# A change to a kernel

A Trainium2 kernel in raw Bass. Each change is traced through the code before it is run; then its result is given, and at the end why.

## The inputs

The reference program's inputs, by name, type and shape:

~~~text
x: float32 [4, 128, 64, 64]
L0_conv_norm_w: float32 [128]
L0_conv_norm_b: float32 [128]
L0_conv_qkv_w: float32 [384, 128]
L0_conv_qkv_b: float32 [384]
L0_conv_proj_w: float32 [128, 128]
L0_conv_proj_b: float32 [128]
L1_conv_feat_s: float32 [4, 128, 64, 64]
L1_conv_W_off: float32 [128, 256, 1, 1]
L1_conv_W_om: float32 [216, 128, 3, 3]
L1_conv_b_om: float32 [216]
L1_conv_W_dcn: float32 [128, 128, 3, 3]
L1_conv_b_dcn: float32 [128]
~~~

## The kernel

This version passes the check below.

~~~python
import numpy as np
import concourse.bass as bass
from concourse import mybir
from contextlib import ExitStack
B, C, HEIGHT, WIDTH = 4, 128, 64, 64
N = HEIGHT * WIDTH
HEADS = 4
HD = C // HEADS
GN_GROUP = 4
GROUPS, TAPS = 8, 9
GC = C // GROUPS
SAMPLES = GROUPS * TAPS
QB = 512
SUB = QB // 128
STEPS_B = N // QB
STEPS = B * STEPS_B
KT = N // 128
PADW = WIDTH + 2
TABLE_TILES = -(-((HEIGHT + 1) * PADW) // 128)
TABLE_ROWS = TABLE_TILES * 128
FEAT_ROWS = TABLE_ROWS + PADW + 2
CORNERS = (0, 1, PADW, PADW + 1)
PATCH = len(CORNERS) * GC
OMC = 3 * SAMPLES
EPS = 1e-5
SCALE = float(HD) ** -0.5
ROUND = 12582912.0
USE_GN = 2
USE_K = N // 1024
USE_V = KT // 8
USES_KV = USE_GN + USE_K + USE_V
USE_Q = 1
USE_MAX = SUB * HEADS * (N // 1024)
USE_M = 2
USE_S = KT * 2
USES_ATT = USE_Q + USE_MAX + USE_M + USE_S + 1
PART_ROWS = ((0, 1, 0, 1), (2, 0))
QPART_ROWS = ((0, 0, 1, 1), (0, 2))
USES_OM = SUB // 2
STEP_COLS = SUB + 1
assert USES_KV % 2 == 0 and USES_ATT % 2 == 0 and USES_OM % 2 == 0
DVE_KV, DVE_ATT, DVE_OM, DVE_POINTS = 14, 10, 2, 12
def build(nc, x, fs, fpad, wq, wk, wv, wproj, woff, wom, wdcn, cols, bv, bom, ident, grp,
          base, steps, g8, out):
    f32, bf16, i32 = mybir.dt.float32, mybir.dt.bfloat16, mybir.dt.int32
    ACT, ALU, AX = mybir.ActivationFunctionType, mybir.AluOpType, mybir.AxisListType
    patches = [nc.dram_tensor(f"patches{b}", (TABLE_ROWS * GROUPS, PATCH), f32, kind="Internal").ap() for b in range(B)]
    k_parts = nc.dram_tensor("k_parts", (3, C, N), bf16, kind="Internal").ap()
    q_parts = nc.dram_tensor("q_parts", (3, C, QB), bf16, kind="Internal").ap()
    with ExitStack() as ctx:
        def sb(name, shape, dt=f32):
            return ctx.enter_context(nc.sbuf_tensor(name, shape, dt))
        def ps(name, shape):
            return ctx.enter_context(nc.psum_tensor(name, shape, f32))
        def sem(name):
            return ctx.enter_context(nc.semaphore(name))
        wq_s, wk_s = sb("wq_s", [128, C]), sb("wk_s", [128, C])
        wv_s, wproj_s, woff_s = sb("wv_s", [128, C]), sb("wproj_s", [128, C]), sb("woff_s", [128, 2, C])
        wom_s, wdcn_s = sb("wom_s", [128, TAPS, OMC]), sb("wdcn_s", [128, TAPS, C])
        cols_s = sb("cols_s", [128, 6])
        norm_w, norm_b, proj_b, dcn_b = (cols_s[:, i:i + 1] for i in range(4))
        q_bias, k_bias = cols_s[:, 4:5], cols_s[:, 5:6]
        bv_s, bom_s = sb("bv_s", [128, C]), sb("bom_s", [128, OMC])
        ident_s, ident_b, grp_s = sb("ident_s", [128, 128]), sb("ident_b", [128, 128], bf16), sb("grp_s", [128, 128])
        base_s, g8_s = sb("base_s", [128, 2 * SAMPLES]), sb("g8_s", [128, SAMPLES])
        steps_s = sb("steps_s", [128, STEPS + 1, STEP_COLS])
        ones_s = sb("ones_s", [128, HD])
        k1 = sb("k1", [128, HEADS, N], bf16)
        k2 = sb("k2", [67, HEADS, N], bf16)
        v = sb("v", [128, KT, C])
        v_bytes = v[:, :, :].rearrange("p k c -> p (k c)")
        k_made = v_bytes[:, 0:1536].bitcast(bf16).rearrange("p (a n) -> p a n", a=3)
        k_rest = v_bytes[:, 1536:2560]
        p = sb("p", [128, 4, 2, QB])
        xb = p[:, :, :, :].rearrange("p a b n -> p (a b n)")
        q_made = xb[:, 0:768].bitcast(bf16).rearrange("p (a n) -> p a n", a=3)
        q_rest = xb[:, 1024:1536]
        q1 = sb("q1", [128, HEADS, QB], bf16)
        q2 = sb("q2", [67, HEADS, QB], bf16)
        xs, fs_s, shared = sb("xs", [128, QB]), sb("fs_s", [128, QB]), sb("shared", [128, QB])
        xn = on = ofs = shared
        mx = sb("mx", [128, SUB * HEADS, 4])
        nm = sb("nm", [128, SUB * HEADS])
        m3 = sb("m3", [128, SUB * HEADS, 3], bf16)
        feat_new, feat_mid, feat_old = sb("feat_new", [128, QB]), sb("feat_mid", [128, QB]), sb("feat_old", [128, QB])
        gn = sb("gn", [128, 16])
        mean_c, stat2, mean_g, var_g = gn[:, 0:2], gn[:, 2:3], gn[:, 3:4], gn[:, 4:5]
        std_g, dif, gain, shift = gn[:, 5:6], gn[:, 6:7], gn[:, 7:8], gn[:, 8:9]
        bns = sb("bns", [128, STEPS_B, 6])
        patch_in, patch_out = sb("patch_in", [128, 2, 4, C]), sb("patch_out", [128, GROUPS, 4, GC])
        win = sb("win", [128, 3, 10, WIDTH])
        om = sb("om", [128, SUB, OMC])
        pos, flo = sb("pos", [128, 2 * SAMPLES]), sb("flo", [128, 2 * SAMPLES])
        tmp = sb("tmp", [128, 2 * SAMPLES])
        lu = sb("lu", [128, 2, SAMPLES, 2])
        idx = sb("idx", [128, SUB, SAMPLES], i32)
        w4 = sb("w4", [128, SUB, SAMPLES, 4])
        g = sb("g", [128, 2, SAMPLES, PATCH])
        val = sb("val", [128, SAMPLES * GC])
        vt = sb("vt", [128, TAPS, 128])
        rl = sb("rl", [128, 128])
        carrier = sb("carrier", [128, 2])
        ring = [ps(f"ring{i}", [128, 2, 512]) for i in range(2)]
        ps_o, ps_l = ps("ps_o", [128, 512]), ps("ps_l", [128, 512])
        ps_x = [ps(f"ps_x{i}", [128, 512]) for i in range(2)]
        consts_loaded, act_setup, dve_setup = sem("consts_loaded"), sem("act_setup"), sem("dve_setup")
        x_loaded, patch_copied, patch_stored = sem("x_loaded"), sem("patch_copied"), sem("patch_stored")
        patch_loaded = [sem("patch_loaded0"), sem("patch_loaded1")]
        gn_stats, std_ready, xn_ready = sem("gn_stats"), sem("std_ready"), sem("xn_ready")
        k_high, k_spilled, k_loaded = sem("k_high"), sem("k_spilled"), sem("k_loaded")
        q_spilled, q_loaded, projected, feat_ready = sem("q_spilled"), sem("q_loaded"), sem("projected"), sem("feat_ready")
        ring_full, ring_free = sem("ring_full"), [sem("ring_free0"), sem("ring_free1")]
        tile_loaded, xn_tile, q_high = sem("tile_loaded"), sem("xn_tile"), sem("q_high")
        max_ready = sem("max_ready")
        p_full, p_used, o_ready = sem("p_full"), sem("p_used"), sem("o_ready")
        win_ready, exp_ready = sem("win_ready"), sem("exp_ready")
        idx_ready = [sem(f"idx_ready{t}") for t in range(SUB)]
        gathered = [sem(f"gathered{t}") for t in range(SUB)]
        val_ready = sem("val_ready")
        x_full, x_free = sem("x_full"), sem("x_free")
        relu_used, out_stored = sem("relu_used"), sem("out_stored")
        dve_kv, dve_att, dve_om, dve_points = sem("dve_kv"), sem("dve_att"), sem("dve_om"), sem("dve_points")
        dve_sample, dve_feats = sem("dve_sample"), sem("dve_feats")
        carrier_set, carried = sem("carrier_set"), sem("carried")
        block = ctx.enter_context(nc.Block())
        const_loads = [(wq_s, wq), (wk_s, wk), (wv_s, wv), (wproj_s, wproj),
                       (woff_s, woff), (wom_s, wom), (wdcn_s, wdcn), (cols_s, cols), (bv_s, bv), (bom_s, bom),
                       (ident_s, ident), (grp_s, grp), (base_s, base), (steps_s, steps), (g8_s, g8)]
        Q_LOADS = len(QPART_ROWS[0]) + len(QPART_ROWS[1])
        K_LOADS = USE_K * (len(PART_ROWS[0]) + len(PART_ROWS[1]))
        CONSTS = 16 * len(const_loads)
        CUTS = (0, KT // 3, 2 * KT // 3, KT)
        def positive(value):
            return not isinstance(value, int) or value > 0
        def before_kv(b, k):
            oms = 0 if isinstance(b, int) and b == 0 else b * STEPS_B - 1
            return b * (USES_KV // 2 + STEPS_B * USES_ATT // 2) + oms * (USES_OM // 2) + k // 2
        def before_att(s, b, k):
            oms = 0 if isinstance(s, int) and s == 0 else s - 1
            return s * (USES_ATT // 2) + b * (USES_KV // 2) + USES_KV // 2 + oms * (USES_OM // 2) + k // 2
        def before_om(s, b, k):
            atts = STEPS * (USES_ATT // 2) if isinstance(s, int) and s == STEPS else s * (USES_ATT // 2) + USES_ATT // 2
            return atts + b * (USES_KV // 2) + USES_KV // 2 + (s - 1) * (USES_OM // 2) + k // 2
        def wait_slot_free(eng, before, k):
            if positive(before):
                eng.wait_ge(ring_free[k % 2], before)
        def wait_slot_read(eng, before, k):
            eng.wait_ge(ring_free[k % 2], before + 1)
        def wait_slot_full(eng, before, k):
            eng.wait_ge(ring_full, before * 2 + (k % 2 + 1))
        class InOrder:
            def __init__(self, eng, semaphore, first):
                self.eng, self.sem, self.first, self.n = eng, semaphore, first, 0
            def __call__(self, instruction):
                instruction.then_inc(self.sem, 1)
                self.n += 1
                self.eng.wait_ge(self.sem, self.first + self.n)
        def does(s):
            if not isinstance(s, int):
                return True, True, True, True, True
            return s < STEPS, 1 <= s <= STEPS, 2 <= s <= STEPS + 1, 3 <= s, 1 <= s <= STEPS + 1
        def walk(eng, prepare, step):
            prepare(0)
            for s in range(4):
                step(s, 0)
            with eng.Fori(4, STEPS_B) as s:
                step(s, 0)
            with eng.Fori(1, B) as b:
                prepare(b)
                with eng.Fori(0, STEPS_B) as i:
                    step(b * STEPS_B + i, b)
            for s in range(STEPS, STEPS + 3):
                step(s, B - 1)
        @block.sync
        def _(sp):
            for dst, src in const_loads:
                sp.dma_start(dst[:], src).then_inc(consts_loaded, 16)
            def prepare(b):
                if positive(b):
                    sp.wait_ge(p_used, b * (STEPS_B * KT))
                sp.dma_start(xb.rearrange("p (s n) -> p s n", s=STEPS_B),
                             x[bass.ds(b * STEPS_B, STEPS_B), :, :].rearrange("s c n -> c s n")).then_inc(x_loaded, 16)
                for c in range(USE_K):
                    u, n = USE_GN + c, slice(c * 1024, (c + 1) * 1024)
                    wait_slot_read(sp, before_kv(b, u), u)
                    sp.dma_start(k_parts[:, :, n].rearrange("a c n -> c a n"), k_made).then_inc(k_spilled, 16)
                    sp.wait_ge(k_spilled, b * (16 * USE_K) + 16 * (c + 1))
                    for dst, parts in zip((k1, k2), PART_ROWS):
                        for r, part in enumerate(parts):
                            sp.dma_start(dst[r * HD:(r + 1) * HD, :, n],
                                         k_parts[part, :, n].rearrange("(h d) n -> d h n", d=HD)).then_inc(k_loaded, 16)
            def step(s, b):
                attend, offsets, sample, late, shift_on = does(s)
                if attend:
                    if positive(s):
                        sp.wait_ge(dve_att, s * DVE_ATT)
                    sp.dma_start(xs[:, :], x[bass.ds(s, 1), :, :].rearrange("s c n -> c (s n)")).then_inc(tile_loaded, 16)
                    sp.dma_start(fs_s[:, :], fs[bass.ds(s, 1), :, :].rearrange("s c n -> c (s n)")).then_inc(tile_loaded, 16)
                    wait_slot_read(sp, before_att(s, b, 0), 0)
                    sp.dma_start(q_parts.rearrange("a c n -> c a n"), q_made).then_inc(q_spilled, 16)
                    sp.wait_ge(q_spilled, s * 16 + 16)
                    for dst, parts in zip((q1, q2), QPART_ROWS):
                        for r, part in enumerate(parts):
                            sp.dma_start(dst[r * HD:(r + 1) * HD, :, :],
                                         q_parts[part, :, :].rearrange("(h d) n -> d h n", d=HD)).then_inc(q_loaded, 16)
                if late:
                    sp.wait_ge(relu_used, (s - 2) * SUB)
                    sp.dma_start(out[bass.ds(s - 3, 1), :, :].rearrange("s c n -> c (s n)"), feat_old[:, :])\
                        .then_inc(out_stored, 16)
            walk(sp, prepare, step)
            sp.wait_ge(out_stored, 16 * STEPS)
        @block.gpsimd
        def _(pool):
            def carry_waits(n):
                if positive(n):
                    pool.wait_ge(carried, n)
                nc.gpsimd.tensor_tensor(carrier[:, 1:2], carrier[:, 0:1], carrier[:, 0:1], ALU.add)\
                    .then_inc(carried, 1)
            nc.gpsimd.memset(carrier[:, 0:1], 0.0).then_inc(carrier_set, 1)
            pool.wait_ge(carrier_set, 1)
            def table_ready(b):
                pool.wait_ge(patch_stored, (b + 1) * (16 * TABLE_TILES))
            def gather(b, u):
                for t in range(SUB):
                    pool.wait_ge(idx_ready[t], u + 1)
                    used = u * SUB + (t - 1)
                    if positive(used):
                        pool.wait_ge(val_ready, used)
                    carry_waits(u * SUB + t)
                    for j in range(SAMPLES):
                        nc.gpsimd.indirect_dma_start(
                            out=g[:, t % 2, j, :], out_offset=None, in_=patches[b],
                            in_offset=bass.IndirectOffsetOnAxis(ap=idx[:, t, j:j + 1], axis=0),
                        ).then_inc(gathered[t], 16)
            table_ready(0)
            gather(0, 0)
            with pool.Fori(1, STEPS_B) as u:
                gather(0, u)
            for b in range(1, B):
                table_ready(b)
                with pool.Fori(b * STEPS_B, (b + 1) * STEPS_B) as u:
                    gather(b, u)
        @block.scalar
        def _(act):
            act.wait_ge(consts_loaded, CONSTS)
            nc.scalar.copy(ident_b[:, :], ident_s[:, :]).then_inc(act_setup, 1)
            nc.scalar.mul(woff_s[:, 1, :], woff_s[:, 1, :], 2.0).then_inc(act_setup, 1)
            def prepare(b):
                act.wait_ge(gn_stats, b * 3 + 3)
                nc.scalar.activation(std_g, var_g, ACT.Sqrt).then_inc(std_ready, 1)
                for c in range(USE_K):
                    u = USE_GN + c
                    wait_slot_full(act, before_kv(b, u), u)
                    spilled = b * (16 * USE_K) + 16 * c
                    if positive(spilled):
                        act.wait_ge(k_spilled, spilled)
                    nc.scalar.activation(k_made[:, 0, :], ring[u % 2][:, :, :].rearrange("p i n -> p (i n)"), ACT.Identity,
                                         bias=k_bias).then_inc(k_high, 1)
            def load_patches(b, j):
                for k, off in enumerate(CORNERS):
                    act.dma_start(patch_in[:, j % 2, k, :], fpad[b, j * 128 + off:j * 128 + off + 128, :])\
                        .then_inc(patch_loaded[j % 2], 16)
            def make_patches(b, j):
                act.wait_ge(patch_loaded[j % 2], 64 * (b * TABLE_TILES // 2 + j // 2 + 1))
                if b * TABLE_TILES + j > 0:
                    act.wait_ge(patch_stored, 16 * (b * TABLE_TILES + j))
                nc.scalar.copy(patch_out[:, :, :, :].rearrange("p g k c -> p k g c"),
                               patch_in[:, j % 2, :, :].rearrange("p k (g c) -> p k g c", g=GROUPS)).then_inc(patch_copied, 1)
                act.wait_ge(patch_copied, b * TABLE_TILES + j + 1)
                act.dma_start(patches[b].rearrange("(r g) d -> r (g d)", g=GROUPS)[j * 128:(j + 1) * 128, :],
                              patch_out[:, :, :, :].rearrange("p g k c -> p (g k c)")).then_inc(patch_stored, 16)
                if j + 2 < TABLE_TILES:
                    load_patches(b, j + 2)
            def head(s, b):
                if isinstance(s, int) and s < B:
                    for j in range(2):
                        load_patches(s, j)
                wait_slot_full(act, before_att(s, b, 0), 0)
                nc.scalar.activation(q_made[:, 0, :], ring[0][:, 0, :], ACT.Identity, bias=q_bias).then_inc(q_high, 1)
            def exps(s, b, kt0, kt1):
                for kt in range(kt0, kt1):
                    for pair in range(2):
                        u = USE_Q + USE_MAX + USE_M + 2 * kt + pair
                        n = 2 * kt + pair
                        wait_slot_full(act, before_att(s, b, u), u)
                        used = s * KT + (kt - 1)
                        if positive(used):
                            act.wait_ge(p_used, used)
                        nc.scalar.activation(p[:, n % 4, :, :], ring[u % 2][:, :, :], ACT.Exp, scale=SCALE)\
                            .then_inc(ring_free[u % 2], 1)
                    if isinstance(s, int) and s < B:
                        for j in range(kt * TABLE_TILES // KT, (kt + 1) * TABLE_TILES // KT):
                            make_patches(s, j)
            def sample_tile(s, t):
                tiles = s * SUB + t
                for part in range(3):
                    act.wait_ge(x_full, tiles * 4 + part + 1)
                    taps = slice(4 * part, min(4 * part + 4, TAPS))
                    width = 128 * (taps.stop - taps.start)
                    nc.scalar.copy(vt[:, taps, :].rearrange("p k n -> p (k n)"), ps_x[part % 2][:, 0:width])\
                        .then_inc(x_free, 1)
                act.wait_ge(x_full, tiles * 4 + 4)
                if positive(tiles):
                    act.wait_ge(relu_used, tiles)
                nc.scalar.activation(rl[:, :], ps_x[1][:, 0:128], ACT.Relu, bias=dcn_b).then_inc(x_free, 1)
            def step(s, b):
                attend, offsets, sample, late, _ = does(s)
                if attend:
                    head(s, b)
                if late:
                    sample_tile(s - 3, 3)
                for t in range(3):
                    if attend:
                        exps(s, b, CUTS[t], CUTS[t + 1])
                    if sample and t < 2:
                        sample_tile(s - 2, t)
                if attend:
                    u = USES_ATT - 1
                    wait_slot_full(act, before_att(s, b, u), u)
                    nc.scalar.copy(ofs[:, :], ring[u % 2][:, 1, :]).then_inc(ring_free[u % 2], 1)
                if offsets:
                    for k in range(2):
                        wait_slot_read(act, before_om(s, b, k), k)
                    nc.scalar.activation(om[:, :, 2 * SAMPLES:], om[:, :, 2 * SAMPLES:], ACT.Exp, scale=-1.0)\
                        .then_inc(exp_ready, 1)
                if sample:
                    sample_tile(s - 2, 2)
            walk(act, prepare, step)
        @block.tensor
        def _(pe):
            pe.wait_ge(consts_loaded, CONSTS)
            pe.wait_ge(act_setup, 2)
            pe.wait_ge(dve_setup, 1)
            mm, tr = nc.tensor.matmul, nc.tensor.transpose
            def prepare(b):
                for u in range(USE_GN):
                    wait_slot_free(pe, before_kv(b, u), u)
                    pe.wait_ge(gn_stats, b * 3 + u + 1)
                    mm(ring[u][:, 0, 0:1], grp_s[:, :], (mean_c[:, 0:1], stat2)[u], start=True, stop=True)\
                        .then_inc(ring_full, 1)
                pe.wait_ge(xn_ready, b + 1)
                for c in range(USE_K):
                    u = USE_GN + c
                    wait_slot_free(pe, before_kv(b, u), u)
                    for i in range(2):
                        lo = (2 * c + i) * 512
                        last = mm(ring[u % 2][:, i, :], wk_s[:, :], xb[:, lo:lo + 512], start=True, stop=True)
                    last.then_inc(ring_full, 1)
                for c in range(USE_V):
                    u = USE_GN + USE_K + c
                    wait_slot_free(pe, before_kv(b, u), u)
                    for i in range(8):
                        lo = (8 * c + i) * 128
                        last = mm(ring[u % 2][:, i // 4, (i % 4) * 128:(i % 4 + 1) * 128], xb[:, lo:lo + 128], wv_s[:, :],
                                  start=True, stop=True)
                    last.then_inc(ring_full, 1)
            def queries(s, b):
                pe.wait_ge(xn_tile, s + 1)
                wait_slot_free(pe, before_att(s, b, 0), 0)
                mm(ring[0][:, 0, :], wq_s[:, :], xn[:, :], start=True, stop=True).then_inc(ring_full, 1)
            def scores_for_max(s, b, sub0, sub1):
                for sub in range(sub0, sub1):
                    for h in range(HEADS):
                        for c in range(4):
                            u = USE_Q + (sub * HEADS + h) * 4 + c
                            wait_slot_free(pe, before_att(s, b, u), u)
                            for i in range(2):
                                lo = (2 * c + i) * 512
                                last = mm(ring[u % 2][:, i, :], q1[:, h, sub * 128:(sub + 1) * 128], k1[:, h, lo:lo + 512],
                                          start=True, stop=True)
                            last.then_inc(ring_full, 1)
            def max_to_rows(s, b):
                pe.wait_ge(max_ready, s + 1)
                for k in range(USE_M):
                    u = USE_Q + USE_MAX + k
                    wait_slot_free(pe, before_att(s, b, u), u)
                    for i in range(2):
                        for h in range(HEADS):
                            last = mm(ring[u % 2][64:67, i, h * 128:(h + 1) * 128], m3[:, (2 * k + i) * HEADS + h, :],
                                      ident_b[:, :], start=True, stop=True)
                    last.then_inc(ring_full, 1)
                for k in range(USE_M):
                    u = USE_Q + USE_MAX + k
                    wait_slot_read(pe, before_att(s, b, u), u)
            def scores(s, b, kt):
                for pair in range(2):
                    u = USE_Q + USE_MAX + USE_M + 2 * kt + pair
                    wait_slot_free(pe, before_att(s, b, u), u)
                    n = slice(kt * 128, (kt + 1) * 128)
                    for i in range(2):
                        h = 2 * pair + i
                        mm(ring[u % 2][:, i, :], k1[:, h, n], q1[:, h, :], start=True, stop=False)
                        last = mm(ring[u % 2][:, i, :], k2[0:67, h, n], q2[:, h, :], start=False, stop=True)
                    last.then_inc(ring_full, 1)
            def weigh(s, b, kt):
                for pair in range(2):
                    u = USE_Q + USE_MAX + USE_M + 2 * kt + pair
                    wait_slot_read(pe, before_att(s, b, u), u)
                if kt == 0 and positive(s):
                    pe.wait_ge(o_ready, s)
                for h in range(HEADS):
                    mm(ps_o[h * HD:(h + 1) * HD, :], v[:, kt, h * HD:(h + 1) * HD], p[:, (2 * kt + h // 2) % 4, h % 2, :],
                       start=kt == 0, stop=kt == KT - 1)
                for h in range(HEADS):
                    last = mm(ps_l[h * HD:(h + 1) * HD, :], ones_s[:, :], p[:, (2 * kt + h // 2) % 4, h % 2, :],
                              start=kt == 0, stop=kt == KT - 1)
                last.then_inc(p_used, 1)
            def project(s, b):
                u = USES_ATT - 1
                pe.wait_ge(o_ready, s + 1)
                wait_slot_free(pe, before_att(s, b, u), u)
                mm(ring[u % 2][:, 0, :], wproj_s[:, :], on[:, :], start=True, stop=True).then_inc(projected, 1)
                pe.wait_ge(feat_ready, s + 1)
                mm(ring[u % 2][:, 1, :], woff_s[:, 0, :], feat_new[:, :], start=True, stop=False)
                mm(ring[u % 2][:, 1, :], woff_s[:, 1, :], fs_s[:, :], start=False, stop=True).then_inc(ring_full, 1)
            def offset_conv(s, b):
                pe.wait_ge(win_ready, s)
                for k in range(USES_OM):
                    wait_slot_free(pe, before_om(s, b, k), k)
                    for i in range(2):
                        for tap in range(TAPS):
                            row = 2 * (2 * k + i) + tap // 3
                            lhs = win[:, tap % 3, row:row + 2, :].rearrange("p r w -> p (r w)")
                            last = mm(ring[k % 2][:, i, 0:OMC], lhs, wom_s[:, tap, :], start=tap == 0, stop=tap == TAPS - 1)
                    last.then_inc(ring_full, 1)
            def sample_tile(s, t):
                tiles = s * SUB + t
                pe.wait_ge(val_ready, tiles + 1)
                for part in range(3):
                    freed = (tiles * 4, tiles * 4, tiles * 4 + 1)[part]
                    if positive(freed):
                        pe.wait_ge(x_free, freed)
                    for tap in range(4 * part, min(4 * part + 4, TAPS)):
                        last = tr(ps_x[part % 2][:, (tap % 4) * 128:(tap % 4 + 1) * 128], val[:, tap * 128:(tap + 1) * 128],
                                  ident_s[:, :])
                    last.then_inc(x_full, 1)
                pe.wait_ge(x_free, tiles * 4 + 3)
                for tap in range(TAPS):
                    last = mm(ps_x[1][:, 0:128], wdcn_s[:, tap, :], vt[:, tap, :], start=tap == 0, stop=tap == TAPS - 1)
                last.then_inc(x_full, 1)
            def step(s, b):
                attend, offsets, sample, late, _ = does(s)
                if attend:
                    queries(s, b)
                    pe.wait_ge(q_loaded, s * (16 * Q_LOADS) + 16 * Q_LOADS)
                    pe.wait_ge(k_loaded, b * (16 * K_LOADS) + 16 * K_LOADS)
                    scores_for_max(s, b, 0, SUB)
                if late:
                    sample_tile(s - 3, 3)
                if attend:
                    max_to_rows(s, b)
                    scores(s, b, 0)
                for t in range(3):
                    if attend:
                        for kt in range(CUTS[t], CUTS[t + 1]):
                            if kt + 1 < KT:
                                scores(s, b, kt + 1)
                            weigh(s, b, kt)
                    if sample and t < 2:
                        sample_tile(s - 2, t)
                if attend:
                    project(s, b)
                if offsets:
                    offset_conv(s, b)
                if sample:
                    sample_tile(s - 2, 2)
            walk(pe, prepare, step)
        @block.vector
        def _(dve):
            V = nc.vector
            V.memset(win[:, :, :, :], 0.0)
            V.memset(feat_mid[:, :], 0.0)
            V.memset(k2[64:67, :, :], 1.0)
            V.memset(ones_s[:, :], 1.0).then_inc(dve_setup, 1)
            dve.wait_ge(dve_setup, 1)
            dve.wait_ge(consts_loaded, CONSTS)
            def split(then, src, bias, made, rest):
                then(V.scalar_tensor_tensor(rest, src, bias, made[:, 0, :], ALU.add, ALU.subtract))
                then(V.tensor_copy(made[:, 1, :], rest))
                return V.tensor_sub(made[:, 2, :], rest, made[:, 1, :])
            def prepare(b):
                then = InOrder(dve, dve_kv, b * DVE_KV)
                dve.wait_ge(x_loaded, b * 16 + 16)
                for c in range(STEPS_B):
                    last = V.bn_stats(bns[:, c, :], xb[:, c * QB:(c + 1) * QB])
                then(last)
                V.memset(gn[:, 15:16], 0.0)
                V.bn_aggr(mean_c, bns[:, :, :].rearrange("p c d -> p (c d)")).then_inc(gn_stats, 1)
                wait_slot_full(dve, before_kv(b, 0), 0)
                V.tensor_copy(mean_g, ring[0][:, 0, 0:1]).then_inc(ring_free[0], 1)
                wait_slot_read(dve, before_kv(b, 0), 0)
                then(V.tensor_sub(dif, mean_c[:, 0:1], mean_g))
                V.scalar_tensor_tensor(stat2, dif, dif, mean_c[:, 1:2], ALU.mult, ALU.add).then_inc(gn_stats, 1)
                wait_slot_full(dve, before_kv(b, 1), 1)
                V.tensor_copy(var_g, ring[1][:, 0, 0:1]).then_inc(ring_free[1], 1)
                wait_slot_read(dve, before_kv(b, 1), 1)
                V.tensor_scalar(var_g, var_g, EPS, None, ALU.add).then_inc(gn_stats, 1)
                dve.wait_ge(std_ready, b + 1)
                then(V.reciprocal(gain, std_g))
                then(V.tensor_mul(gain, gain, norm_w))
                then(V.tensor_mul(dif, mean_g, gain))
                then(V.tensor_sub(shift, norm_b, dif))
                V.tensor_scalar(xb, xb, gain, shift, ALU.mult, ALU.add).then_inc(xn_ready, 1)
                for c in range(USE_K):
                    u = USE_GN + c
                    dve.wait_ge(k_high, b * USE_K + c + 1)
                    split(then, ring[u % 2][:, :, :].rearrange("p i n -> p (i n)"), k_bias, k_made, k_rest)\
                        .then_inc(ring_free[u % 2], 1)
                    wait_slot_read(dve, before_kv(b, u), u)
                dve.wait_ge(k_spilled, b * (16 * USE_K) + 16 * USE_K)
                for c in range(USE_V):
                    u = USE_GN + USE_K + c
                    wait_slot_full(dve, before_kv(b, u), u)
                    V.tensor_tensor(v[:, 8 * c:8 * c + 8, :], ring[u % 2][:, :, :].rearrange("p i (k n) -> p (i k) n", n=128),
                                    bv_s[:, :].unsqueeze(1).to_broadcast([128, 8, 128]), ALU.add).then_inc(ring_free[u % 2], 1)
                assert then.n == DVE_KV, then.n
            def queries(s, b, then):
                dve.wait_ge(tile_loaded, s * 32 + 32)
                V.tensor_scalar(xn[:, :], xs[:, :], gain, shift, ALU.mult, ALU.add).then_inc(xn_tile, 1)
                dve.wait_ge(q_high, s + 1)
                split(then, ring[0][:, 0, :], q_bias, q_made, q_rest).then_inc(ring_free[0], 1)
            def maxima(s, b, sub0, sub1):
                for n in range(sub0 * HEADS, sub1 * HEADS):
                    for c in range(4):
                        u = USE_Q + n * 4 + c
                        wait_slot_full(dve, before_att(s, b, u), u)
                        V.tensor_reduce(mx[:, n, c:c + 1], ring[u % 2][:, :, :], AX.XY, ALU.max).then_inc(ring_free[u % 2], 1)
            def split_max(s, b, then):
                for u in (USE_Q + USE_MAX - 2, USE_Q + USE_MAX - 1):
                    wait_slot_read(dve, before_att(s, b, u), u)
                then(V.tensor_reduce(nm[:, :], mx[:, :, :], AX.X, ALU.max, negate=True))
                for part in range(2):
                    then(V.tensor_copy(m3[:, :, part], nm[:, :]))
                    then(V.tensor_sub(nm[:, :], nm[:, :], m3[:, :, part]))
                V.tensor_copy(m3[:, :, 2], nm[:, :]).then_inc(max_ready, 1)
                for k in range(USE_M):
                    u = USE_Q + USE_MAX + k
                    wait_slot_full(dve, before_att(s, b, u), u)
                    for i in range(2):
                        sub = 2 * k + i
                        last = V.tensor_copy(q2[64:67, :, sub * 128:(sub + 1) * 128],
                                             ring[u % 2][64:67, i, :].rearrange("p (h n) -> p h n", h=HEADS))
                    last.then_inc(ring_free[u % 2], 1)
            def project(s, b, then):
                dve.wait_ge(p_used, s * KT + KT)
                then(V.reciprocal(on[:, :], ps_l[:, :]))
                V.tensor_mul(on[:, :], ps_o[:, :], on[:, :]).then_inc(o_ready, 1)
                u = USES_ATT - 1
                dve.wait_ge(projected, s + 1)
                V.scalar_tensor_tensor(feat_new[:, :], ring[u % 2][:, 0, :], proj_b, xs[:, :], ALU.add, ALU.add)\
                    .then_inc(feat_ready, 1)
                wait_slot_read(dve, before_att(s, b, u), u)
            columns = ((slice(1, WIDTH), slice(0, WIDTH - 1)), (slice(0, WIDTH), slice(0, WIDTH)),
                       (slice(0, WIDTH - 1), slice(1, WIDTH)))
            def shift_window(s, then):
                rows = ofs[:, :].rearrange("p (r w) -> p r w", w=WIDTH)
                then(V.tensor_scalar(win[:, :, 0, :], win[:, :, 8, :], edge(s), None, ALU.mult))
                for d, (to, of) in enumerate(columns):
                    last = V.tensor_copy(win[:, d, 1:9, to], rows[:, :, of])
                then(last)
            def edge(s):
                return steps_s[:, bass.ds(s, 1), SUB:SUB + 1].rearrange("p s c -> p (s c)")
            def offsets_out(s, b, then):
                if isinstance(s, int) and s == STEPS:
                    V.memset(win[:, :, 9, :], 0.0).then_inc(win_ready, 1)
                else:
                    for d, (to, of) in enumerate(columns):
                        last = V.tensor_scalar(win[:, d, 9, to], ofs[:, of], edge(s), None, ALU.mult)
                    last.then_inc(win_ready, 1)
                for k in range(USES_OM):
                    wait_slot_full(dve, before_om(s, b, k), k)
                    V.tensor_tensor(om[:, 2 * k:2 * k + 2, :], ring[k % 2][:, :, 0:OMC],
                                    bom_s[:, :].unsqueeze(1).to_broadcast([128, 2, OMC]), ALU.add).then_inc(ring_free[k % 2], 1)
                dve.wait_ge(exp_ready, s)
                m = om[:, :, 2 * SAMPLES:]
                then(V.tensor_scalar(m, m, 1.0, None, ALU.add))
                then(V.reciprocal(m, m))
            def points(s, t):
                then = InOrder(dve, dve_points, (s * SUB + t) * DVE_POINTS)
                def const(col):
                    return steps_s[:, bass.ds(s, 1), col:col + 1].rearrange("p s c -> p (s c)")
                y, xx = slice(0, SAMPLES), slice(SAMPLES, 2 * SAMPLES)
                then(V.tensor_scalar(tmp[:, y], base_s[:, y], const(t), None, ALU.add))
                V.tensor_add(pos[:, xx], base_s[:, xx], om[:, t, xx])
                then(V.tensor_add(pos[:, y], tmp[:, y], om[:, t, y]))
                then(V.tensor_scalar(pos[:, :], pos[:, :], -1.0, float(HEIGHT), ALU.max, ALU.min))
                then(V.tensor_scalar(flo[:, :], pos[:, :], ROUND, None, ALU.add))
                then(V.tensor_scalar(flo[:, :], flo[:, :], ROUND, None, ALU.subtract))
                then(V.tensor_tensor(tmp[:, :], flo[:, :], pos[:, :], ALU.is_gt))
                then(V.tensor_sub(flo[:, :], flo[:, :], tmp[:, :]))
                then(V.tensor_scalar(flo[:, :], flo[:, :], float(HEIGHT - 1), None, ALU.min))
                frac = lu[:, :, :, 1].rearrange("p a j -> p (a j)")
                then(V.tensor_sub(frac, pos[:, :], flo[:, :]))
                V.tensor_scalar(lu[:, :, :, 0].rearrange("p a j -> p (a j)"), frac, -1.0, 1.0, ALU.mult, ALU.add)
                then(V.scalar_tensor_tensor(tmp[:, y], flo[:, y], float(PADW * GROUPS), g8_s[:, :], ALU.mult, ALU.add))
                V.scalar_tensor_tensor(idx[:, t, :], flo[:, xx], float(GROUPS), tmp[:, y], ALU.mult, ALU.add)\
                    .then_inc(idx_ready[t], 1)
                then(V.tensor_tensor(lu[:, 0, :, :], lu[:, 0, :, :],
                                     om[:, t, 2 * SAMPLES:].unsqueeze(2).to_broadcast([128, SAMPLES, 2]), ALU.mult))
                then(V.tensor_tensor(w4[:, t, :, :].rearrange("p j (a b) -> p j a b", a=2),
                                     lu[:, 0, :, :].unsqueeze(3).to_broadcast([128, SAMPLES, 2, 2]),
                                     lu[:, 1, :, :].unsqueeze(2).to_broadcast([128, SAMPLES, 2, 2]), ALU.mult))
                assert then.n == DVE_POINTS, then.n
            def sample_tile(s, t):
                tiles = s * SUB + t
                then = InOrder(dve, dve_sample, tiles)
                dve.wait_ge(gathered[t], s * (16 * SAMPLES) + 16 * SAMPLES)
                patch = g[:, t % 2, :, :].rearrange("p j (k c) -> p (j k) c", c=GC)
                then(V.tensor_tensor(patch, patch, w4[:, t, :, :].rearrange("p j k -> p (j k)").unsqueeze(2)
                                     .to_broadcast([128, SAMPLES * 4, GC]), ALU.mult))
                if positive(tiles):
                    dve.wait_ge(x_full, tiles * 4)
                V.tensor_reduce(val[:, :].rearrange("p (j c) -> p j c", c=GC),
                                g[:, t % 2, :, :].rearrange("p j (k c) -> p j c k", c=GC), AX.X, ALU.add)\
                    .then_inc(val_ready, 1)
            def add_tile(s, t):
                dve.wait_ge(x_free, (s * SUB + t) * 4 + 4)
                n = slice(t * 128, (t + 1) * 128)
                V.tensor_add(feat_old[:, n], feat_old[:, n], rl[:, :]).then_inc(relu_used, 1)
            def move_features(s):
                then = InOrder(dve, dve_feats, (s - 1) * 2)
                if not isinstance(s, int) or s > 2:
                    dve.wait_ge(out_stored, (s - 2) * 16)
                then(V.tensor_copy(feat_old[:, :], feat_mid[:, :]))
                then(V.tensor_copy(feat_mid[:, :], feat_new[:, :]))
            def step(s, b):
                attend, offsets, sample, late, move = does(s)
                att = InOrder(dve, dve_att, s * DVE_ATT)
                omt = InOrder(dve, dve_om, (s - 1) * DVE_OM)
                if attend:
                    queries(s, b, att)
                    maxima(s, b, 0, SUB)
                if late:
                    add_tile(s - 3, 2)
                    sample_tile(s - 3, 3)
                if sample:
                    points(s - 2, 3)
                if attend:
                    split_max(s, b, att)
                if sample:
                    sample_tile(s - 2, 0)
                if late:
                    add_tile(s - 3, 3)
                if move:
                    move_features(s)
                if sample:
                    add_tile(s - 2, 0)
                    sample_tile(s - 2, 1)
                if attend:
                    project(s, b, att)
                if offsets:
                    offsets_out(s, b, omt)
                    points(s - 1, 0)
                    points(s - 1, 1)
                if attend:
                    shift_window(s, att)
                if sample:
                    add_tile(s - 2, 1)
                    sample_tile(s - 2, 2)
                if offsets:
                    points(s - 1, 2)
                assert not attend or att.n == DVE_ATT, att.n
                assert not offsets or omt.n == DVE_OM, omt.n
            walk(dve, prepare, step)
def _steps(a):
    return a.reshape(B, C, STEPS_B, QB).transpose(0, 2, 1, 3).reshape(STEPS, C, QB)
def _constants():
    part = np.arange(128)
    ident = np.eye(128, dtype=np.float32)
    grp = (part[:, None] // GN_GROUP == part[None, :] // GN_GROUP).astype(np.float32) / GN_GROUP
    tap = np.arange(SAMPLES) // GROUPS
    group = np.arange(SAMPLES) % GROUPS
    base = np.concatenate([(part // WIDTH)[:, None] - 1 + tap // 3, (part % WIDTH)[:, None] - 1 + tap % 3], 1)
    step = np.zeros((STEPS + 1, STEP_COLS), np.float32)
    for s in range(STEPS + 1):
        step[s, :SUB] = 8 * (s % STEPS_B) + 2 * np.arange(SUB)
        step[s, SUB] = float(s % STEPS_B != 0)
    g8 = np.broadcast_to((PADW + 1) * GROUPS + group, (128, SAMPLES))
    return ident, grp, base.astype(np.float32), np.broadcast_to(step, (128, *step.shape)), g8.astype(np.float32)
def kernel(x, L0_conv_norm_w, L0_conv_norm_b, L0_conv_qkv_w, L0_conv_qkv_b, L0_conv_proj_w, L0_conv_proj_b,
           L1_conv_feat_s, L1_conv_W_off, L1_conv_W_om, L1_conv_b_om, L1_conv_W_dcn, L1_conv_b_dcn):
    import concourse.bacc as bacc
    from concourse.bass_utils import run_bass_kernel_spmd
    ident, grp, base, steps, g8 = _constants()
    wq, wk, wv = (np.asarray(w) for w in np.split(np.asarray(L0_conv_qkv_w), 3))
    bq, bk, bv = (np.asarray(w) for w in np.split(np.asarray(L0_conv_qkv_b), 3))
    def om_order(w):
        off = w[:2 * SAMPLES].reshape(GROUPS, TAPS, 2, *w.shape[1:])
        off = np.moveaxis(off, (2, 1, 0), (0, 1, 2)).reshape(2 * SAMPLES, *w.shape[1:])
        m = np.swapaxes(w[2 * SAMPLES:].reshape(GROUPS, TAPS, *w.shape[1:]), 0, 1).reshape(SAMPLES, *w.shape[1:])
        return np.concatenate([off, m], 0)
    cols = np.stack([L0_conv_norm_w, L0_conv_norm_b, L0_conv_proj_b, L1_conv_b_dcn, bq, bk], 1)
    feat = np.asarray(L1_conv_feat_s)
    fpad = np.zeros((B, FEAT_ROWS, C), feat.dtype)
    fpad[:, :(HEIGHT + 2) * PADW].reshape(B, HEIGHT + 2, PADW, C)[:, 1:-1, 1:-1] = feat.transpose(0, 2, 3, 1)
    taps = om_order(np.asarray(L1_conv_W_om)).reshape(OMC, C, TAPS).transpose(1, 2, 0)
    arrays = dict(
        x=_steps(np.asarray(x)), fs=_steps(feat), fpad=fpad, wq=wq.T, wk=wk.T, wv=wv.T,
        wproj=np.asarray(L0_conv_proj_w).T,
        woff=np.asarray(L1_conv_W_off).reshape(C, 2, C).transpose(2, 1, 0), wom=taps,
        wdcn=np.asarray(L1_conv_W_dcn).reshape(C, C, TAPS).transpose(1, 2, 0), cols=cols,
        bv=np.broadcast_to(bv, (128, C)), bom=np.broadcast_to(om_order(np.asarray(L1_conv_b_om)), (128, OMC)),
        ident=ident, grp=grp, base=base, steps=steps, g8=g8)
    nc = bacc.Bacc("TRN2", target_bir_lowering=False, num_devices=1)
    ins, args = {}, []
    for name, a in arrays.items():
        ins[f"in_{name}"] = np.ascontiguousarray(a)
        args.append(nc.dram_tensor(f"in_{name}", a.shape, mybir.dt.from_np(a.dtype), kind="ExternalInput").ap())
    out = nc.dram_tensor("out", (STEPS, C, QB), mybir.dt.float32, kind="ExternalOutput").ap()
    build(nc, *args, out)
    got = run_bass_kernel_spmd(nc, [ins], core_ids=[0]).results[0]["out"]
    return got.reshape(B, STEPS_B, C, QB).transpose(0, 2, 1, 3).reshape(B, C, HEIGHT, WIDTH)
~~~

## The check

Each version is built for the chip and then run in the instruction-level simulator with its race detector on. The run must end, and the outputs must be finite and agree with the reference within bounds. A version can fail by a data race, a semaphore race, a deadlock, NaN or inf, wrong values, a read of memory that it has not written, or a refusal by the build. The simulator fills memory that was never written with NaN and refuses most reads of bytes that still belong to an earlier tile.

## Change 1, to the kernel above

~~~diff
--- before.py
+++ after.py
@@ -37,6 +37,7 @@
 PART_ROWS = ((0, 1, 0, 1), (2, 0))
 QPART_ROWS = ((0, 0, 1, 1), (0, 2))
 USES_OM = SUB // 2
+RUN, RESTS = 2, 3
 STEP_COLS = SUB + 1
 assert USES_KV % 2 == 0 and USES_ATT % 2 == 0 and USES_OM % 2 == 0
 DVE_KV, DVE_ATT, DVE_OM, DVE_POINTS = 14, 10, 2, 12
@@ -99,7 +100,7 @@
         val = sb("val", [128, SAMPLES * GC])
         vt = sb("vt", [128, TAPS, 128])
         rl = sb("rl", [128, 128])
-        carrier = sb("carrier", [128, 2])
+        carrier = sb("carrier", [128, 2 + SAMPLES // RUN * RESTS])
         ring = [ps(f"ring{i}", [128, 2, 512]) for i in range(2)]
         ps_o, ps_l = ps("ps_o", [128, 512]), ps("ps_l", [128, 512])
         ps_x = [ps(f"ps_x{i}", [128, 512]) for i in range(2)]
@@ -121,7 +122,7 @@
         relu_used, out_stored = sem("relu_used"), sem("out_stored")
         dve_kv, dve_att, dve_om, dve_points = sem("dve_kv"), sem("dve_att"), sem("dve_om"), sem("dve_points")
         dve_sample, dve_feats = sem("dve_sample"), sem("dve_feats")
-        carrier_set, carried = sem("carrier_set"), sem("carried")
+        carrier_set, carried, rested = sem("carrier_set"), sem("carried"), sem("rested")
         block = ctx.enter_context(nc.Block())
         const_loads = [(wq_s, wq), (wk_s, wk), (wv_s, wv), (wproj_s, wproj),
                        (woff_s, woff), (wom_s, wom), (wdcn_s, wdcn), (cols_s, cols), (bv_s, bv), (bom_s, bom),
@@ -226,8 +227,16 @@
                     used = u * SUB + (t - 1)
                     if positive(used):
                         pool.wait_ge(val_ready, used)
+                    if positive(u * SUB + t):
+                        pool.wait_ge(rested, u * SUB + t)
                     carry_waits(u * SUB + t)
                     for j in range(SAMPLES):
+                        if j % RUN == 0:
+                            for _ in range(RESTS):
+                                col = 2 + (j // RUN) * RESTS + _
+                                last = nc.gpsimd.tensor_tensor(carrier[:, col:col + 1], carrier[:, 0:1], carrier[:, 0:1], ALU.add)
+                            if j + RUN == SAMPLES:
+                                last.then_inc(rested, 1)
                         nc.gpsimd.indirect_dma_start(
                             out=g[:, t % 2, j, :], out_offset=None, in_=patches[b],
                             in_offset=bass.IndirectOffsetOnAxis(ap=idx[:, t, j:j + 1], axis=0),
~~~

### Trace

1. Hunks in order.
 - Hunk 1 adds `RUN, RESTS = 2, 3`, host constants only.
 - Hunk 2 widens SBUF `carrier` from `[128, 2]` to `[128, 2 + SAMPLES // RUN * RESTS]`, f32.
 - Hunk 3 adds one semaphore, `rested`.
 - Hunk 4, in `gather` on the Pool queue, adds a wait on `rested` before `carry_waits`. Inside the `j` loop it adds three one-column adds into `carrier` before every second gather, and one increment of `rested` per tile.
 - No PSUM bank, DRAM tensor or other engine's code changes.

2. Shape and index range. SAMPLES = 8·9 = 72, so 72 // 2 · 3 = 108 and `carrier` is `[128, 110]`. `col = 2 + (j // RUN) * RESTS + _`: j=0 gives columns 2, 3, 4; j=36 gives 2+54 = 56, 57, 58; j=70 gives 2+105 = 107, 108, 109. The last index is 109, inside 110. All 108 columns differ, and none is column 0 or 1.

3. Space. The bytes per partition, before the change:
 - Weights: wq, wk, wv, wproj 2048; woff 1024; wom 7776; wdcn 4608; total 15456.
 - cols 24, bv 512, bom 864, ident 512, ident_b 256, grp 512, base 576, g8 288, steps 33·5·4 = 660, ones 128: 4332, running 19788.
 - k1 32768, k2 32768, v 16384, p 16384, q1 and q2 8192: 106496, running 126284.
 - xs, fs_s, shared 6144; mx 256; nm 64; m3 96; feats 6144; gn 64; bns 192: 12960, running 139244.
 - patch_in 4096, patch_out 2048, win 7680, om 3456, pos and flo 1152, tmp 576, lu 1152, idx 1152, w4 4608: 25920, running 165164.
 - g 36864, val 4608, vt 4608, rl 512: 46592, running 211756.
 
 `carrier` goes from 8 to 440, so the total goes from 211764 to 212196. The Trainium skill (SBUF) gives about 208 KiB usable on trn2, which is 212992. That leaves 796 bytes. Rounding each tensor up to 32 bytes adds 8 for `cols_s`, 12 for `steps_s` and 8 for `carrier`: 212224, still 768 below. It fits, though narrowly, and the limit is stated only as approximate.

4. Legality of the added instruction. `nc.gpsimd.tensor_tensor(carrier[:, col:col + 1], carrier[:, 0:1], carrier[:, 0:1], ALU.add)` has the operand form of the add in `carry_waits`: f32, SBUF only, both inputs and the output over partitions 0–127, a 4-byte aligned start. Pool's ban on PSUM is not touched. The quadrant rule for two inputs concerns VectorE, and here every operand starts at partition 0.

5. Who writes the bytes read? Only column 0 is read. `nc.gpsimd.memset(carrier[:, 0:1], 0.0).then_inc(carrier_set, 1)` is followed by `pool.wait_ge(carrier_set, 1)` before any gather. So no NaN fill is read. Columns 2..109 are never read by anything. The values 0+0 go nowhere, so no output can change through them.

6. Within one tile, do two adds collide on the Pool queue with nothing between them? The skill warns that consecutive Pool instructions are no barrier between the Q7 cores. Here they write distinct columns and all read a column that nobody writes after the memset. The neighbouring `carrier[:, 1:2]` add writes column 1, also distinct bytes. Each core touches only its own 16 partitions. No pair in a tile shares a written byte.

7. Across tiles the same columns are rewritten: tile n writes column 2, and tile n+1 writes column 2. What orders that pair? The increment sits on `last` under `if j + RUN == SAMPLES`, inside `if j % RUN == 0`. 70 is even and 70+2 = 72, so it fires once per tile, on the write of column 109.
 - u=0, t=0: `positive(0)` is false, no wait; afterwards `rested` reaches 1.
 - u=0, t=1: waits for 1; afterwards 2. t=3 waits for 3; afterwards 4.
 - First loop trip u=1, t=0: the value is an expression, `positive` returns True, waits for 4, which holds.
 - Middle, u=16, t=2 in batch 2's loop: waits for 66; 16·4+2 = 66 tiles have finished.
 - Last, u=31, t=3: waits for 127; 127 tiles precede it.
 
 Every wait needs all the earlier increments, so none is met early.

8. Does completion of the column-109 add cover the 107 earlier writes of that tile, which increment nothing? This needs an order on completion, not merely on issue. The skill (TensorE, PSUM) calls GpSimd's queue strict FIFO, per Q7. By the GPSIMD page each core finishes its share of one instruction before starting the next, and completion means that the data has landed for all eight cores. A core that signals the 108th add has therefore passed its own share of the earlier ones, and each column's writes on a partition belong to one core. With `pool.wait_ge(rested, u * SUB + t)` ahead of the next tile's first add, the rewrite is ordered. That the detector models Pool this way is not printed; on DVE, `then(last)` in `shift_window` covers three copies with one increment in the same fashion.

9. Could `rested` be a semaphore race? Only Pool increments it, by 1, and only Pool waits on it. The increment to n+1 is issued after the wait for n has passed. There is no clear and no other engine's increment. The largest value is 128.

10. Could the new wait deadlock? Its increments come from earlier instructions of the same in-order queue. Those adds have no semaphore waits of their own: the preceding `idx_ready`, `val_ready`, `carried` waits are unchanged. At tile n, `rested` = n depends only on tile n-1 having been issued, and tile n-1's last add precedes its last two gathers (j=70 and 71), so it does not depend on those two landing.

11. Effect on the gathers. `idx_ready[t]` and `val_ready` are still waited for ahead of every DMA of the tile, because the added adds come after those waits on the same queue. `gathered[t]` still receives 72·16 = 1152 per tile, which is what `dve.wait_ge(gathered[t], s * (16 * SAMPLES) + 16 * SAMPLES)` expects. DVE may hold Pool off the shared port, or the reverse, but that lock lasts one instruction and only costs time. About 13800 small adds in all delay the gathers, and the consumers wait by semaphore.

12. Builder side. `_` is a local of `gather`, used as an integer; `last` is bound before `last.then_inc`. The wait value `u * SUB + t` is the expression already passed to `carry_waits`. One more semaphore joins a list of roughly fifty-five.

13. Weighing. No certain fault was met. The riskiest new access is the rewrite of columns 2..109 by the next tile, closed by `pool.wait_ge(rested, u * SUB + t)` with Pool's in-order completion. Behind it is the SBUF margin of under 800 bytes. The forecast is a pass.

Verdict before the run: it passes the check (chance of passing: 90 in 100).

### Result

The version passed the check. It also gave the right result on a Trainium2 chip.

## Why change 1 passed

A near version failed with a data race:

~~~text
RaceCondition: Serialization hazard (Pool instruction with Q7 core 6 writing SBUF partitions 96-111 then Pool instruction with Q7 core 0 writing SBUF partitions 96-111): the earlier instruction is Pool instruction #7 and engine Pool is only synchronized with Pool instructions through #5 when the current instruction issues; two Q7 cores both reading, or both writing, the same 16 SBUF partitions at the same time can corrupt data and hang the Pool engine (seen on trn2 hardware). Make the Pool engine wait for the earlier instruction's completion before it issues the current one.
Earlier instruction:
[cut]
~~~

From that version to this one:

~~~diff
--- before.py
+++ after.py
@@ -38,5 +38,5 @@
 QPART_ROWS = ((0, 0, 1, 1), (0, 2))
 USES_OM = SUB // 2
-RUN = 2
+RUN, RESTS = 2, 3
 STEP_COLS = SUB + 1
 assert USES_KV % 2 == 0 and USES_ATT % 2 == 0 and USES_OM % 2 == 0
@@ -68,6 +68,5 @@
         ones_s = sb("ones_s", [128, HD])
         k1 = sb("k1", [128, HEADS, N], bf16)
-        k2 = sb("k2", [128, HEADS, N], bf16)
-        rest = k2[96:128, 0, 0:1024]
+        k2 = sb("k2", [67, HEADS, N], bf16)
         v = sb("v", [128, KT, C])
         v_bytes = v[:, :, :].rearrange("p k c -> p (k c)")
@@ -102,5 +101,5 @@
         vt = sb("vt", [128, TAPS, 128])
         rl = sb("rl", [128, 128])
-        carrier = sb("carrier", [128, 2])
+        carrier = sb("carrier", [128, 2 + SAMPLES // RUN * RESTS])
         ring = [ps(f"ring{i}", [128, 2, 512]) for i in range(2)]
         ps_o, ps_l = ps("ps_o", [128, 512]), ps("ps_l", [128, 512])
@@ -124,5 +123,5 @@
         dve_kv, dve_att, dve_om, dve_points = sem("dve_kv"), sem("dve_att"), sem("dve_om"), sem("dve_points")
         dve_sample, dve_feats = sem("dve_sample"), sem("dve_feats")
-        carrier_set, carried = sem("carrier_set"), sem("carried")
+        carrier_set, carried, rested = sem("carrier_set"), sem("carried"), sem("rested")
         block = ctx.enter_context(nc.Block())
         const_loads = [(wq_s, wq), (wk_s, wk), (wv_s, wv), (wproj_s, wproj),
@@ -229,8 +228,14 @@
                     if positive(used):
                         pool.wait_ge(val_ready, used)
+                    if positive(u * SUB + t):
+                        pool.wait_ge(rested, u * SUB + t)
                     carry_waits(u * SUB + t)
                     for j in range(SAMPLES):
                         if j % RUN == 0:
-                            nc.gpsimd.memset(rest, 0.0)
+                            for _ in range(RESTS):
+                                col = 2 + (j // RUN) * RESTS + _
+                                last = nc.gpsimd.tensor_tensor(carrier[:, col:col + 1], carrier[:, 0:1], carrier[:, 0:1], ALU.add)
+                            if j + RUN == SAMPLES:
+                                last.then_inc(rested, 1)
                         nc.gpsimd.indirect_dma_start(
                             out=g[:, t % 2, j, :], out_offset=None, in_=patches[b],
~~~

The place where this could most easily have broken is the partition start of the added Pool instructions. Each `nc.gpsimd.tensor_tensor(carrier[:, col:col + 1], carrier[:, 0:1], carrier[:, 0:1], ALU.add)` starts at partition 0, as do the add in `carry_waits` and the opening memset. The Q7 cores are counted from the operand's start, so core 6 always has partitions 96-111 and core 0 never does.

The near version issued `nc.gpsimd.memset(rest, 0.0)` with `rest = k2[96:128, 0, 0:1024]`. There core 0 writes 96-111. Its message names core 6 on the same partitions in Pool instruction #7, likely the `carrier[:, 1:2]` add, with Pool synchronized only through #5. The rule, from the message, is that two Q7 cores writing the same 16 partitions need a completion wait, whichever bytes they write. The GPSIMD page agrees that consecutive Pool instructions are no barrier between cores.

Adds of one tile write different columns. Reuse of the columns by the next tile is ordered by `pool.wait_ge(rested, u * SUB + t)`, whose increment sits on the last add of the tile. No run without that wait is shown.

The trace in hindsight. Steps 4, 6 and 8 decided it: "every operand starts at partition 0", "Each core touches only its own 16 partitions", and one increment on the tile's last add. They hold, but the trace never asked whether a different start would move a core onto another core's partitions, which is the hazard of the near version; it closed that risk without naming it.

Step 12 miscounts with "roughly fifty-five" semaphores: the passing kernel has 51, and `rested` makes 52. The sums of steps 2, 3, 7 and 11 recount correctly.

The result settles two doubts: the build accepted the SBUF total, and the detector accepted the one increment that covers the tile's earlier adds, which step 8 had left unprinted.

To carry over. When compute instructions are added to a Pool queue, check that every operand starts at the same partition as its unwaited neighbours, since a different start can put another Q7 core on the same 16 partitions even where no bytes overlap.
